# A change to a kernel

A Trainium2 kernel in raw Bass. Each change is traced through the code before it is run; then its result is given, and at the end why.

## The inputs

The reference program's inputs, by name, type and shape:

~~~text
L0_attn_hidden_states: float32 [8, 512, 128]
L0_attn_in_proj_w: float32 [512, 128]
L0_attn_conv_w: float32 [256, 1, 4]
L0_attn_conv_b: float32 [256]
L0_attn_x_proj_w: float32 [96, 256]
L0_attn_dt_proj_w: float32 [256, 64]
L0_attn_dt_proj_b: float32 [256]
L0_attn_dt_ln_w: float32 [64]
L0_attn_b_ln_w: float32 [16]
L0_attn_c_ln_w: float32 [16]
L0_attn_A_log: float32 [256, 16]
L0_attn_D: float32 [256]
L0_attn_out_proj_w: float32 [128, 256]
L0_ffn_gate_w: float32 [8, 128]
L0_ffn_gate_b: float32 [8]
L0_ffn_expert_bias: float32 [8]
L0_ffn_w1: float32 [8, 128, 512]
L0_ffn_b1: float32 [8, 512]
L0_ffn_w2: float32 [8, 512, 128]
L0_ffn_b2: float32 [8, 128]
L1_attn_Wq: float32 [128, 128]
L1_attn_bq: float32 [128]
L1_attn_Wk: float32 [128, 128]
L1_attn_bk: float32 [128]
L1_attn_Wv: float32 [128, 128]
L1_attn_bv: float32 [128]
L1_attn_Wo: float32 [128, 128]
L1_attn_bo: float32 [128]
L1_ffn_w_gate: int32 [384, 128]
L1_ffn_w_up: int32 [384, 128]
L1_ffn_w_down: int32 [128, 384]
~~~

## The kernel

This version passes the check below. Parts that the changes do not touch are left out, as marked.

~~~python
from contextlib import ExitStack
import numpy as np
import concourse.bass as bass
from concourse import mybir
F32 = mybir.dt.float32
BF16 = mybir.dt.bfloat16
I32 = mybir.dt.int32
U32 = mybir.dt.uint32
ALU = mybir.AluOpType
ACT = mybir.ActivationFunctionType
AX_X = mybir.AxisListType.X
P = 128
B, L, H = 8, 512, 128
NT = L // P
I, N, R, KC = 256, 16, 64, 4
NH = I // P
E, FF = 8, 512
FC = FF // P
HEADS, HD = 16, 8
WIN = 32
GQ = 32
G = L // GQ
KW = GQ + 2 * WIN
RG = 4
HID = 384
HC = HID // P
# ... lines 27 to 29 left out
XW = R + 2 * N
TT = B * NT
MG = 4
NM = -(-(TT + E - 1) // MG) * MG
PACK = {}
_at = 0
for _name, _width in (("in_proj", 2 * I), ("x_proj", NH * XW), ("out_proj", NH * H), ("dt_proj", I),
# ... lines 37 to 39 left out
                      ("expert_b", E), ("ident", P), ("band", 3 * KW), ("heads", RG),
# ... lines 41 to 43 left out
PACK_W = _at
ROUTE_SLOTS, ROUTE_TILES = 22, 25
RING = 4
MOE_BANKS = 3
WX_RING = 5
WX_B1, WX_W2, WX_B2 = FF, FF + FC, FF + FC + FC * H
WX = WX_B2 + H
CONSTS, FFN_CONSTS = 19, 21
# ... lines 52 to 78 stand in the diff
LAST_AT = {0: [("v2", 0), ("v3", 0)], 3: [("avg", 0), ("attnT", 0)], 4: [("fin", 0), ("y_out", 0)], 6: [("fg", 0), ("fs", 0), ("fu", 0), ("fh", 0)], 8: [("fg", 1), ("fs", 1), ("fu", 1), ("fh", 1)], 10: [("fg", 2), ("fs", 2), ("fu", 2), ("fh", 2)],
           12: [("ffn_down", 0)], 13: [("proj", 0), ("proj", 1)],
           16: [("proj", 2), ("y_last", 2), ("values", G - 3), ("own", G - 4), ("own", G - 3)],
           18: [("values", G - 1), ("own", G - 2), ("own", G - 1), ("proj", 3), ("y_last", 3)]}
LAG = {"pre": -1, "scan": 0, "attn": 1, "late": 2, "finish": 2}
def plan():
    def of(kind, slot):
        for lane, at in (("late", slot + SLOTS), ("attn", slot)):
            for g in range(G):
                begin = ATTN_AT + 1 * g // 1
                if at == begin + {"scores": 0, "exp": 1, "values": 2}[kind] and (kind != "values" or g == G - 1):
                    yield lane, g
    slots = []
    for slot in range(SLOTS):
        units = []
# ... lines 94 to 100 stand in the diff
        if n is not None:
            units.append(("scan", "step", n))
        units += MID.get(slot, [])
        if n is not None:
            units.append(("scan", "product", n))
        units += [(lane, "averages", g) for lane, g in of("values", slot)]
        units += [("scan", "sum", m) for m in range(N - 1) if STEP_AT[m] + SUM_LAG == slot]
        units += [(lane, "rowmax", g) for lane, g in of("scores", slot)]
        units += [(lane, "turn", g) for lane, g in of("exp", slot)]
        units += REST.get(slot, [])
        if n is not None:
            units.append(("scan", "spread", n))
        slots.append(units)
    return slots
PLAN_AT = plan()
PLAN = [unit for units in PLAN_AT for unit in units]
def last_turn():
    a, f = B - 1, B - 2
    out = [("y_end", 0, a), ("rdT", 0, f), ("gated", 0, a), ("yT", 0, a)]
    out += [(name, 0, a) for name in ("out", "x1", "ln_a", "ln_b", "q", "k", "v0", "v1")]
    for t in range(G + 3):
        if 1 <= t <= G:
            out.append(("exp", t - 1, a))
        if t < G:
            out.append(("scores", t, a))
        if 2 <= t < G + 2:
            out += [("scale", t - 2, a), ("turn", t - 2, a)]
        if O_LAST <= t < G:
            out.append(("own", t - O_LAST, a))
        if t < G:
            out.append(("rowmax", t, a))
        out += [(name, k, f if name in ("avg", "attnT", "fin", "y_out") else a) for name, k in LAST_AT.get(t, [])]
# ... lines 133 to 135 left out
def early():
    at = {}
    def put(turn, slot, *units):
        at.setdefault((turn, slot), []).extend(units)
    for k in range(B):
# ... lines 141 to 145 left out
        if k > 0:
            put(-1, k, ("gate", k - 1))
    put(-1, B, ("gate", B - 1))
# ... lines 149 to 153 left out
    for m in range(NM + 2):
        slot = MOE_AT + m * (SLOTS - MOE_AT) // (NM + 2)
        if m >= 2:
            put(0, slot, ("add", m - 2))
        if m + 1 < NM:
            put(0, slot, ("xt", m + 1))
        if m < NM:
            put(0, slot, ("up", m))
        if 1 <= m <= NM:
            put(0, slot, ("down", m - 1))
    put(1, 0, ("clear", 0), ("slots", 0), *[("rows", j) for j in range(NT)])
    return at
# ... lines 166 to 173 stand in the diff
    return {"scores": [f"s{k}"], "turn": [f"pT{k}"], "fg": [f"gate{k}"], "fu": [f"up{k}"], "ln_b": ["xnT"], "yT": ["yT0", "yT1"],
# ... lines 175 to 181 stand in the diff
L1_ORDER = [(turn - LAG[lane], key) for turn in range(1, B) for lane, name, k in PLAN
            if lane in ("attn", "late", "finish") and 0 <= turn - LAG[lane] for key in keys(name, k)]
L1_ORDER += [(b, key) for name, k, b in LAST for key in keys(name, k)]
L1_AT = {use: i for i, use in enumerate(L1_ORDER)}
assert len(L1_AT) == len(L1_ORDER)
def l1_bank(b, key):
    if b == B - 1:
        return LAST_BANK[key]
    return 5 if (b, key) == (B - 2, "fin") else L1_BANK[key]
# ... lines 191 to 197 stand in the diff
def program(nc, hidden, pack, wx_d, ffn_d, xn_d, xs_d, ys_d, bc_d, rd_d, out):
    ctx = ExitStack()
    with ctx:
        def sb(name, shape, dt=F32):
            return ctx.enter_context(nc.sbuf_tensor(name, shape, dt))
        def bank(name):
            return ctx.enter_context(nc.psum_tensor(name, [P, 512], F32))
        def sem(name):
            return ctx.enter_context(nc.semaphore(name))
        pk = sb("pk", [P, PACK_W])
        def pc(name, rows=P):
            a, z = PACK[name]
            return pk[0:rows, a:z]
        ffn = sb("ffn", [P, 3, HID])
        identb = sb("identb", [P, P], BF16)
        bandb = sb("bandb", [P, 3, RG, KW], BF16)
# ... lines 214 to 219 left out
        q_scale = sb("q_scale", [P, RG])
        q_bias = sb("q_bias", [P, RG])
# ... lines 222 to 236 left out
        xnT = sb("xnT", [P, L + KC - 1])
        u = sb("u", [P, NH, L])
        xsq = sb("xsq", [P, NT, XW])
        ss = sb("ss", [P, NT, 3])
        ms = sb("ms", [P, NT, 3])
        rr = sb("rr", [P, NT, 3])
        xdr = sb("xdr", [P, NT, XW])
        xdn = sb("xdn", [P, NT, XW])
        dtT = sb("dtT", [XW, L])
# ... lines 246 to 248 left out
        dw_all = sb("dw", [P, NH, L])
        tg = sb("tg", [P, NH, L])
        dt = [sb(f"dt{k}", [P, NH, L])[:] for k in range(2)]
        dtu = [sb(f"dtu{k}", [P, NH, L])[:] for k in range(2)]
# ... lines 253 to 256 left out
        dab, de, dw, dln = z[0][:], z[1][:], dw_all[:], tg[:]
        yg = dtu
# ... lines 259 to 295 left out
        rden = sb("rden", [P, RG, G])
        rdenT = sb("rdenT", [RG * G, 4, GQ])
        o_all = sb("o_all", [P, 4, G, GQ])
        fth = sb("fth", [P, L])
        fsg = sb("fsg", [P, L])
        fh = sb("fh", [P, HC, L])
        ffn_i = fh[:, :, 0:HID].bitcast(I32)
        attnT = fsg
        y_out = sb("y_out", [P, NT, H])
# ... lines 305 to 315 left out
        a_flat = o_all[:].rearrange("p h g q -> p (h g q)")
# ... lines 317 to 320 left out
        h_T = [fh[:, k, :] for k in range(MOE_BANKS)]
        o_own = fth
        o_last = hst[0][:, 0, :]
        k_flat_b = rbuf[:, 1, :]
        rd_rows = y_out[:].rearrange("p j d -> p (j d)")
        ys = [y_out[:], fsg[:].rearrange("p (j d) -> p j d", d=H)]
# ... lines 327 to 346 left out
        s_full1 = sem("work_l1_full")
# ... lines 348 to 390 left out
        s_own, s_rdst, s_rdin = sem("own_head_rows_in"), sem("rden_stored"), sem("rden_rows_in")
        s_avg, s_attnT = sem("averages_ready"), sem("attnT_ready")
        block = ctx.enter_context(nc.Block())
        def seq(dram, b):
            if isinstance(b, int):
                return dram[b, :, :].rearrange("(j p) d -> p j d", p=P)
            return dram[bass.ds(b, 1), :, :].rearrange("o (j p) d -> p (o j) d", p=P)
        def tiles(dram, i):
            if isinstance(i, int):
                return dram[i, :, :, :].rearrange("j p d -> p j d")
            return dram[bass.ds(i, 1), :, :, :].rearrange("o j p d -> p (o j) d")
        def full0(eng, b, key):
# ... lines 403 to 413 stand in the diff
            return banks[l1_bank(b, key)]
        def free1(b, key):
            return s_free1[l1_bank(b, key)]
        def full1(eng, b, key):
# ... lines 418 to 428 stand in the diff
        def take1_after(eng, b, key, *read):
            take1(eng, b, key)
            for r in read:
                done1(eng, b, r)
        def before(eng, s, n):
            if isinstance(n, int) and n <= 0:
                return
            eng.wait_ge(s, n)
        def iterations(eng, body):
            for it in range(-1, B + 2):
                body(it, it % 2)
        def units(it):
# ... lines 441 to 443 left out
            for slot in range(SLOTS if it < B else 0):
                for lane, name, k in PLAN_AT[slot]:
                    b = it - LAG[lane]
                    if name in ("slots", "rows") and b == 0:
                        b = B
                    if not isinstance(b, int) or 0 <= b < B:
                        yield name, k, b, LAG[lane] % 2
                if isinstance(it, int):
                    for name, k in EARLY_AT.get((it, slot), []):
                        yield name, k, 0, 0
        @block.sync
        def _(sp):
# ... lines 456 to 463 left out
            def weights(m):
                e = sp.value_load(tile_e[0:1, m:m + 1], min_val=0, max_val=E - 1)
                sp.dma_start(wx[m % WX_RING], wx_d[:, bass.ds(e, 1), :].rearrange("p o c -> p (o c)")).then_inc(
# ... lines 467 to 495 left out
                    if k + WX_RING < NM or k % MG == MG - 1:
                        sp.wait_ge(s_myc, k + 1)
                    if k + WX_RING < NM:
                        weights(k + WX_RING)
                    if k % MG == MG - 1:
                        sp.dma_start(tiles(ys_d, r), ys[r % 2]).then_inc(s_yst[r % 2], 16)
            def bc_rows(b, n):
# ... lines 503 to 523 stand in the diff
                    early(name, k)
                    if name == "dtT":
                        done0(sp, b, "dtT")
                        sp.dma_start(bc_d[b], dtT[R:XW, :]).then_inc(s_bcd, 16)
                    if name == "start":
                        sp.wait_ge(s_bcd, b * 16 + 16)
                        for n in range(RING - 1):
# ... lines 531 to 546 stand in the diff
                        for r in range(RG):
                            q = slice(32 * r, 32 * r + 32)
                            sp.dma_start(kT[q, r, WIN:WIN + L], k_flat_b[q, :]).then_inc(s_kin, 16)
                    if name == "y_out":
                        done1(sp, b, "fin")
                        sp.dma_start(seq(out, b), y_out[:]).then_inc(s_out, 16)
                    if name == "y_last":
                        j = slice(0, 3) if k == 2 else slice(3, 4)
                        sp.wait_ge(s_ylast, k - 1)
                        sp.dma_start(seq(out, b)[:, j, :], y_out[:, j, :]).then_inc(s_out, 16)
                    if name == "slots":
                        done1(sp, b - 1, "out")
# ... lines 559 to 565 left out
        def _(dve):
# ... lines 567 to 569 left out
            v.memset(xnT[:], 0.0).then_inc(s_const, 1)
# ... lines 571 to 598 left out
            v.scalar_tensor_tensor(w_k, w_k, 0.5, pc("in_proj")[:, 0:I].unsqueeze(1).to_broadcast([P, KC, I]),
# ... lines 600 to 603 left out
            for k in range(3):
                q = slice(32 * k, 32 * k + 1)
# ... lines 606 to 614 left out
            v.tensor_copy(bandb[:], pc("band").rearrange("p (v k) -> p v k", v=3).unsqueeze(2)
                          .to_broadcast([P, 3, RG, KW])).then_inc(s_const, 1)
# ... lines 617 to 620 left out
            v.tensor_scalar(q_scale[:], pc("heads"), float(HD) ** -0.5, None, ALU.mult).then_inc(s_const, 1)
            v.tensor_scalar(q_bias[:], pc("heads"), pc("bq"), float(HD) ** -0.5, ALU.mult, ALU.mult).then_inc(s_const, 1)
# ... lines 623 to 727 left out
            def pre(name, b, par):
# ... lines 729 to 740 left out
                elif name == "ss":
                    dve.wait_ge(s_xsq, b + 1)
                    for k, (a, w) in enumerate(((0, R), (R, N), (R + N, N))):
                        v.tensor_reduce(ss[:, :, k], xsq[:, :, a:a + w], AX_X, ALU.add).then_inc(s_ss, 1)
                    dve.wait_ge(s_ss, b * 6 + 3)
                    for k, w in enumerate((R, N, N)):
                        v.tensor_scalar(ms[:, :, k], ss[:, :, k], 1.0 / w, RMS_EPS, ALU.mult, ALU.add).then_inc(s_ss, 1)
# ... lines 748 to 760 left out
                elif name == "dw":
                    dve.wait_ge(s_de, b + 1)
                    v.tensor_scalar(dw, de, 1.0, None, ALU.add).then_inc(s_dw, 1)
                    dve.wait_ge(s_dw, b + 1)
                    v.scalar_tensor_tensor(dc[:], dw, -1.0, de, ALU.add, ALU.subtract).then_inc(s_dc, 1)
                elif name == "dt":
                    dve.wait_ge(s_dc, b * 2 + 1)
                    dve.wait_ge(s_dln, b + 1)
                    v.tensor_tensor(dc[:], dln, dc[:], ALU.subtract).then_inc(s_dc, 1)
                    dve.wait_ge(s_dc, b * 2 + 2)
                    done0(dve, b, "dtp1")
                    v.tensor_tensor(dt[par], dc[:], drl, ALU.add).then_inc(s_dt, 1)
                elif name == "dtu":
                    dve.wait_ge(s_dt, b + 1)
                    done0(dve, b, "hs1")
                    if not isinstance(b, int) or b >= 2:
                        full1(dve, b - 2, "out")
                    v.tensor_tensor(dtu[par], dt[par], u[:], ALU.mult).then_inc(s_dtu, 1)
                elif name == "start":
                    times_b(0, b, par)
            def own_head(g, b):
                if g < G - O_LAST:
                    key, a = f"s{g + O_LAST}", O_AT
                else:
                    key, a = ("oK" if g < G - 2 else "oL"), g % 2 * P
# ... lines 786 to 795 left out
            def layer1(name, k, b, par):
                if name == "gated":
                    dve.wait_ge(s_ys, b * (N + 1) + N + 1)
                    for h in range(NH):
                        v.tensor_tensor(dtu[par][:, h, :], y_bank[h][:], sg[par][:, h, :], ALU.mult).then_inc(s_yg, 1)
                elif name == "x1":
# ... lines 802 to 805 left out
                elif name == "ln_a":
                    done1(dve, b, "out")
# ... lines 808 to 817 left out
                elif name == "k" and b == B - 1:
                    full1(dve, b, name)
                    full1(dve, b - 1, "oL")
                    for r in range(RG):
                        q = slice(32 * r, 32 * r + 32)
                        last = v.tensor_scalar(kT[q, r, WIN:WIN + L], w1k(b, name)[q, :], pc("bk")[q, :], None, ALU.add)
                    last.then_inc(free1(b, name), 1)
                elif name in ("v2", "v3") and b == B - 1:
                    j = int(name[1:])
                    full1(dve, b, name)
                    v.tensor_copy(vw[:, 4 * j:4 * j + 4, :, :],
                                  w1k(b, name)[0:KW, :].rearrange("p (g r d) -> p g r d", g=4, r=RG)).then_inc(free1(b, name), 1)
                elif name == "scale":
                    done1(dve, b, f"s{k}")
                    if k == 0:
                        full1(dve, b - 1, "rdT")
                    v.reciprocal(rden[:, :, k], den[:, :, k]).then_inc(s_rden, 1)
                    dve.wait_ge(s_rden, b + k + 1)
                    v.tensor_tensor(pexp[k % 2][:], pexp[k % 2][:], rden[:, :, k:k + 1].to_broadcast([P, RG, KW]),
# ... lines 837 to 839 left out
                elif name == "y_last":
                    before(dve, s_out, b * 16)
                    full1(dve, b, f"fin{k}")
                    j = slice(0, 3) if k == 2 else slice(3, 4)
                    n = 3 if k == 2 else 1
                    v.tensor_tensor(y_out[:, j, :], x1r[par][:, j, :],
                                    w1k(b, f"fin{k}")[:, 0:n * H].rearrange("p (j d) -> p j d", d=H), ALU.add).then_inc(s_ylast, 1)
                elif name == "rowmax":
                    full1(dve, b, f"s{k}")
                    v.tensor_reduce(nmax[:, k, :], w1k(b, f"s{k}")[:, 0:RG * KW].rearrange("p (r k) -> p r k", r=RG),
                                    AX_X, ALU.max, negate=True).then_inc(s_nmax, 1)
                elif name == "rden":
                    done1(dve, b, f"s{G - 1}")
                    if not isinstance(b, int) or b >= 1:
                        full1(dve, b - 1, "rdT")
                    v.reciprocal(rden[:], den[:]).then_inc(s_rden, 1)
                elif name == "fs":
                    dve.wait_ge(s_fth, b * HC + k + 1)
                    v.scalar_tensor_tensor(fsg[:], fth[:], 1.0, w1k(b, f"gate{k}")[:], ALU.add,
                                           ALU.mult).then_inc(free1(b, f"gate{k}"), 1)
                elif name == "fh":
                    full1(dve, b, f"up{k}")
                    done1(dve, b, f"gate{k}")
                    v.tensor_tensor(fh[:, k, :], fsg[:], w1k(b, f"up{k}")[:], ALU.mult).then_inc(free1(b, f"up{k}"), 1)
                elif name == "y_out":
                    before(dve, s_out, b * 16)
                    full1(dve, b, "fin")
                    v.tensor_tensor(y_out[:], x1r[par][:], w1k(b, "fin")[:].rearrange("p (j d) -> p j d", d=H),
                                    ALU.add).then_inc(free1(b, "fin"), 1)
            def body(it, par):
                for name, k, b, odd in units(it):
                    if isinstance(it, int):
# ... lines 872 to 876 left out
                    elif name == "slots":
                        before(dve, s_moe, b * 16 * NT)
                        v.tensor_tensor(slot_b[:], slot_f[:, 4 * b:4 * b + 4] if isinstance(b, int) else
                                        slot_f[:, bass.ds(b * 4, 4)],
                                        one[:].to_broadcast([P, NT]), ALU.mult).then_inc(s_slot, 1)
                    else:
                        pre(name, b, 1 - par)
# ... lines 884 to 886 left out
        def _(act):
# ... lines 888 to 891 left out
            def early(name, k):
# ... lines 893 to 900 left out
                elif name == "up":
# ... lines 902 to 904 left out
                    for c in range(FC):
                        q = slice(c * P, (c + 1) * P)
# ... lines 907 to 916 left out
            def pre(name, b, par):
                if name == "xnT":
                    full0(act, b, name)
                    s.copy(xnT[:, 1:1 + L], bank0[:]).then_inc(s_free0, 1)
                elif name in ("th0", "th1"):
# ... lines 922 to 924 left out
                elif name in ("zg0", "zg1"):
# ... lines 926 to 929 left out
                elif name == "xdbl":
# ... lines 931 to 934 left out
                elif name == "dtT":
                    full0(act, b, name)
                    before(act, s_bcd, b * 16)
                    s.copy(dtT[:], bank0[0:XW, :]).then_inc(s_free0, 1)
                elif name in ("dtp0", "dtp1"):
                    h = int(name[3:])
                    full0(act, b, name)
                    s.activation(dab[:, h, :], bank0[:], ACT.Abs, bias=pc("dt_b")[:, h:h + 1]).then_inc(s_dab, 1)
                elif name == "de":
# ... lines 944 to 949 stand in the diff
                elif name == "start":
                    decays(0, b, par)
            def layer1(name, k, b, par):
                if name == "yT":
                    for h in range(NH):
                        full1(act, b, f"yT{h}")
                        s.copy(dtu[par][:, h, :], w1k(b, f"yT{h}")[:]).then_inc(free1(b, f"yT{h}"), 1)
                elif name == "ln_b":
# ... lines 958 to 961 left out
                    full1(act, b, "xnT")
                    s.copy(xn1T[:, WIN:WIN + L], w1k(b, "xnT")[:]).then_inc(free1(b, "xnT"), 1)
                elif name == "q":
                    full1(act, b, name)
                    q = w1k(b, name)[:].rearrange("p (g q) -> p g q", q=GQ)
                    for r in range(RG):
# ... lines 968 to 974 left out
                elif name in ("v0", "v1") or (name in ("v2", "v3") and b < B - 1):
                    j = int(name[1:])
                    full1(act, b, name)
                    s.copy(vw[:, 4 * j:4 * j + 4, :, :],
                           w1k(b, name)[0:KW, :].rearrange("p (g r d) -> p g r d", g=4, r=RG)).then_inc(free1(b, name), 1)
                elif name == "exp":
                    act.wait_ge(s_nmax, b * G + k + 1)
                    if k >= 2:
                        full1(act, b, f"pT{k - 2}")
                    elif not isinstance(b, int) or b >= 1:
                        full1(act, b - 1, f"pT{G - 2 + k}")
                    if k == 0:
                        before(act, s_rden, b)
                    for r in range(RG):
                        last = s.activation(pexp[k % 2][:, r, :], w1k(b, f"s{k}")[:, r * KW:(r + 1) * KW], ACT.Exp,
                                            bias=nmax[:, k, r:r + 1], accum_out=den[:, r, k:k + 1])
                        if b < B - 1:
                            last.then_inc(s_pexp if r < RG - 1 or k >= O_LAG else free1(b, f"s{k}"), 1)
                    if b == B - 1:
                        last.then_inc(free1(b, f"s{k}"), 1)
                    elif k >= O_LAG:
                        if k == O_LAG:
                            before(act, s_own, b * 256)
                        s.copy(o_all[:, :, k - O_LAG, :],
                               w1k(b, f"s{k}")[:, O_AT:O_AT + P].rearrange("p (h q) -> p h q", h=4)).then_inc(free1(b, f"s{k}"), 1)
                elif name == "turn":
                    full1(act, b, f"pT{k}")
                    s.copy(pT[k % 4][:], w1k(b, f"pT{k}")[0:KW, :]).then_inc(free1(b, f"pT{k}"), 1)
# ... lines 1003 to 1010 stand in the diff
                           w1k(b, "oL")[:, 0:O_LAG * P].rearrange("p (g h q) -> p g h q", g=O_LAG, h=4)).then_inc(free1(b, "oL"), 1)
                elif name == "rdT":
                    full1(act, b, name)
                    before(act, s_rdst, b * 64)
                    s.copy(rdenT[:].rearrange("p h q -> p (h q)"), w1k(b, name)[0:RG * G, 0:P]).then_inc(free1(b, name), 1)
                elif name == "attnT":
                    act.wait_ge(s_avg, b + 1)
                    done1(act, b, f"up{HC - 1}")
                    s.activation(attnT[:], fth[:], ACT.Identity, bias=pc("bv")).then_inc(s_attnT, 1)
            def body(it, par):
                for name, k, b, odd in units(it):
                    if isinstance(it, int):
# ... lines 1023 to 1026 left out
                    else:
                        pre(name, b, 1 - par)
# ... lines 1029 to 1031 left out
        def _(pool):
            g_ = nc.gpsimd
            g_.memset(rbuf[:], 0.0).then_inc(s_constp, 1)
            def zero_slots():
                pool.wait_ge(s_constp, 1)
                pool.dma_start(xs_d.rearrange("i j p d -> (i j p d)").rearrange("(q r n) -> q r n", q=P, n=L),
                               rbuf[:, 0:1, :].to_broadcast([P, NM * H // L, L])).then_inc(s_zero, 16)
            pool.wait_ge(s_const, 1)
            def early(name, k):
# ... lines 1041 to 1048 left out
                elif name == "scatter":
                    pool.wait_ge(s_route, ROUTE_SLOTS)
                    for t in range(TT):
                        g_.indirect_dma_start(xs_d.rearrange("i j p d -> (i j p) d"),
                                              bass.IndirectOffsetOnAxis(ap=slot_u[:, t:t + 1], axis=0),
# ... lines 1054 to 1057 left out
            def rows(j, b):
# ... lines 1059 to 1065 left out
                g_.indirect_dma_start(x_res[:, j, :], None, ys_d.rearrange("i j p d -> (i j p) d"),
                                      bass.IndirectOffsetOnAxis(ap=slot_b[:, j:j + 1], axis=0),
                                      compute_op=ALU.add).then_inc(s_moe, 16)
            def bc(b):
                done0(pool, b, "xdbl")
                if not isinstance(b, int) or b >= 1:
                    full0(pool, b - 1, "dtT")
                g_.tensor_tensor(xdn[:], xdr[:], pc("ln_row").unsqueeze(1).to_broadcast([P, NT, XW]),
                                 ALU.mult).then_inc(s_bc3, 1)
            def times_c(b, n):
# ... lines 1076 to 1078 left out
                g_.tensor_tensor(hc[n % 2][:], hst[n % 2][:], bcr[n % RING][:, 1:2, :].to_broadcast([P, NH, L]),
                                 ALU.mult).then_inc(s_hc, 1)
            def body(it, par):
                for name, k, b, odd in units(it):
                    if isinstance(it, int):
# ... lines 1084 to 1086 left out
                    elif name == "rows":
                        rows(k, b)
                    elif name == "avg":
                        pool.wait_ge(s_own, b * 256 + 256)
                        pool.wait_ge(s_rdin, b * 16 + 16)
                        g_.tensor_tensor(fth[:], fth[:], rd_rows, ALU.mult).then_inc(s_avg, 1)
                    elif name == "ss":
# ... lines 1094 to 1106 left out
        def _(pe):
# ... lines 1108 to 1168 left out
            def pre(name, b, par):
# ... lines 1170 to 1219 left out
            def layer1(name, k, b, par):
                if name == "y_end":
                    sum_y(b, N - 1)
                elif name == "yT":
# ... lines 1224 to 1228 left out
                    for h in range(NH):
# ... lines 1230 to 1232 left out
                        for j in range(NT):
                            q = slice(j * P, (j + 1) * P)
                            last = t.transpose(w1k(b, key)[:, q], dtu[par][:, h, q], ident)
                        last.then_inc(s_full1, 1)
                elif name == "out":
                    take1(pe, b, name)
                    for h in range(NH):
                        done1(pe, b, f"yT{h}")
                    for j in range(NT):
                        q = slice(j * P, (j + 1) * P)
                        for h in range(NH):
                            last = t.matmul(w1k(b, name)[:, q], dtu[par][:, h, q], pc("out_proj")[:, h * P:(h + 1) * P],
                                            start=(h == 0), stop=(h == NH - 1))
                    last.then_inc(s_full1, 1)
                elif name == "ln_b":
                    take1(pe, b, "xnT")
                    for j in range(NT):
                        pe.wait_ge(s_xn1, b * NT + j + 1)
                        last = t.transpose(w1k(b, "xnT")[:, j * P:(j + 1) * P], xn1[:, j, :], ident)
                    last.then_inc(s_full1, 1)
                elif name in ("q", "k"):
                    take1_after(pe, b, name, "xnT")
                    t.matmul(w1k(b, name)[:], pc("w" + name), xn1T[:, WIN:WIN + L], start=True,
                             stop=True).then_inc(s_full1, 1)
                elif name in ("v0", "v1", "v2", "v3"):
# ... lines 1258 to 1264 left out
                elif name == "scores":
                    key = f"s{k}"
                    if k == 0:
                        done1(pe, b, "q")
                        if b < B - 1:
                            pe.wait_ge(s_kin, b * 64 + 64)
                        else:
                            done1(pe, b, "k")
                    take1(pe, b, key)
                    v = 0 if k == 0 else (2 if k == G - 1 else 1)
                    t.matmul(w1k(b, key)[:, 0:RG * KW], identb[:], bandb[:, v, :, :].rearrange("p r k -> p (r k)"),
                             start=True, stop=False)
                    last = t.matmul(w1k(b, key)[:, 0:RG * KW], qbd[:, k, :, :].rearrange("p h q -> p (h q)"),
# ... lines 1278 to 1282 left out
                elif name == "turn":
# ... lines 1284 to 1287 left out
                    for r in range(RG):
                        if b == B - 1:
                            pass
                        elif r < RG - 1 or k >= O_LAG:
                            pe.wait_ge(s_pexp, b * PEXP_N + k * RG - min(k, O_LAG) + r + 1)
                        else:
                            done1(pe, b, f"s{k}")
                        last = t.transpose(w1k(b, key)[0:KW, r * P:(r + 1) * P], pexp[k % 2][:, r, :], ident)
                    last.then_inc(s_full1, 1)
                elif name == "values":
                    key = keys(name, k)[0]
                    first = k - 1 if b == B - 1 else G - O_LAG
                    take1(pe, b, key)
                    for g in range(first, k + 1):
                        last = values(g, b, key, (g - first) * P)
                    last.then_inc(s_full1, 1)
# ... lines 1304 to 1311 stand in the diff
                    take1(pe, b, name)
                    pe.wait_ge(s_rden, b + 1)
                    t.transpose(w1k(b, name)[0:RG * G, 0:P], rden[:].rearrange("p r g -> p (r g)"), ident).then_inc(s_full1, 1)
                elif name == "ffn_down":
                    for key, a, n in (("fin2", 0, 3), ("fin3", 3, 1)):
                        take1(pe, b, key)
                        for c in range(HC):
                            done1(pe, b, f"up{c}")
                        t.matmul(w1k(b, key)[:, 0:n * H].rearrange("p (j d) -> p j d", d=H), onesb[0:96, :],
                                 bias_rows[:].unsqueeze(1).to_broadcast([96, n, H]), start=True, stop=False)
                        for j in range(n):
                            q = slice((a + j) * P, (a + j + 1) * P)
                            for c in range(HC):
                                t.matmul(w1k(b, key)[:, j * P:(j + 1) * P], fh[:, c, q], ffn[:, 2, c * P:(c + 1) * P],
# ... lines 1326 to 1333 left out
                elif name == "fin":
                    take1_after(pe, b, name, *[f"up{c}" for c in range(HC)])
                    if isinstance(b, int) and b == 0:
                        pe.wait_ge(s_bias, 9)
                    t.matmul(w1k(b, name)[:].rearrange("p (j d) -> p j d", d=H), onesb[0:96, :],
                             bias_rows[:].unsqueeze(1).to_broadcast([96, NT, H]), start=True, stop=False)
                    for j in range(NT):
                        q = slice(j * P, (j + 1) * P)
                        for c in range(HC):
                            t.matmul(w1k(b, name)[:, q], fh[:, c, q], ffn[:, 2, c * P:(c + 1) * P], start=False, stop=False)
                    pe.wait_ge(s_attnT, b + 1)
                    for j in range(NT):
                        q = slice(j * P, (j + 1) * P)
                        last = t.matmul(w1k(b, name)[:, q], attnT[:, q], pc("wo"), start=False, stop=(j == NT - 1))
                    last.then_inc(s_full1, 1)
            def body(it, par):
                for name, k, b, odd in units(it):
                    if isinstance(it, int):
# ... lines 1352 to 1356 left out
                    else:
                        pre(name, b, 1 - par)
                        layer1(name, k, b, (par + odd) % 2)
            iterations(pe, body)
def kernel(**inputs):
# ... lines 1362 to 1367 left out
    def rows(m):
        return np.concatenate([m, np.zeros((P - m.shape[0], m.shape[1]), m.dtype)], axis=0)
    def spread(m):
# ... lines 1371 to 1375 left out
    parts = {
        "in_proj": a["L0_attn_in_proj_w"].T, "x_proj": cols(a["L0_attn_x_proj_w"].T),
        "out_proj": cols(a["L0_attn_out_proj_w"].T), "dt_proj": rows(a["L0_attn_dt_proj_w"].T),
        "wq": a["L1_attn_Wq"], "wk": a["L1_attn_Wk"], "wv": a["L1_attn_Wv"], "wo": a["L1_attn_Wo"],
        "conv_row": spread(a["L0_attn_conv_w"].reshape(I, KC).T), "conv_b": spread(a["L0_attn_conv_b"]),
# ... lines 1381 to 1383 left out
        "bv": a["L1_attn_bv"].reshape(H, 1), "bo_row": spread(a["L1_attn_bo"]),
        "ln_row": spread(ln_row),
        "gate_b": spread(a["L0_ffn_gate_b"]), "expert_b": spread(a["L0_ffn_expert_bias"]),
        "ident": np.eye(P, dtype=f),
        "band": np.concatenate(band, axis=1), "heads": (np.arange(P)[:, None] % 32 // HD == np.arange(RG)).astype(f),
        "expert_no": spread(np.arange(E, dtype=f)), "rms_n": spread(np.array([1 / R, 1 / N, 1 / N], f)),
        "below": np.triu(np.ones((P, P), f), 1), "tile_at": spread(np.arange(NM, dtype=f) * P),
# ... lines 1391 to 1409 left out
    rd_d = nc.dram_tensor("rd_d", (B, RG, 4, G, GQ), F32, kind="Internal").ap()
# ... lines 1411 to 1413 left out
~~~

## The check

Each version is built for the chip and then run in the instruction-level simulator with its race detector on. The run must end, and the outputs must be finite and agree with the reference within bounds. A version can fail by a data race, a semaphore race, a deadlock, NaN or inf, wrong values, a read of memory that it has not written, or a refusal by the build. The simulator fills memory that was never written with NaN and refuses most reads of bytes that still belong to an earlier tile.

## Change 1, to the kernel above

~~~diff
--- before.py
+++ after.py
@@ -52,27 +52,26 @@
 DVE_C = 4
 MOE_AT = 4
 SLOTS = 28
-ATTN_AT = 10
-STEP_AT = (0, 1, 3, 4, 6, 8, 10, 12, 14, 16, 17, 19, 21, 22, 24, 26)
+ATTN_AT = 7
+STEP_AT = (0, 1, 2, 3, 4, 5, 6, 8, 10, 12, 14, 16, 18, 20, 23, 25)
 EDGE = [("attn", "y_end"), ("finish", "rdT"), ("pre", "xnT"), ("attn", "gated"), ("attn", "yT"), ("scan", "init"), ("attn", "out"), ("pre", "hs0")]
-HEAD = {11: [("pre", "sg0", 0)], 12: [("pre", "sg1", 0)], 15: [("pre", "drl0", 0)], 16: [("pre", "drl1", 0)],
-        18: [("attn", "fs", 0)], 19: [("attn", "fh", 0)], 20: [("attn", "fs", 1)], 21: [("attn", "fh", 1)],
-        22: [("attn", "fs", 2)], 23: [("attn", "fh", 2)]}
-MID = {3: [("scan", "slots", 0)], 8: [("pre", "ss", 0)], 19: [("pre", "dw", 0)], 24: [("pre", "dt", 0)], 26: [("pre", "dtu", 0)]}
-REST = {1: [("attn", "x1", 0)],
-        2: [("attn", "ln_a", 0), ("pre", "th0", 0), ("pre", "u0", 0)],
-        3: [("attn", "ln_b", 0), ("pre", "hs1", 0)],
-        4: [("pre", "th1", 0), ("pre", "u1", 0), ("attn", "q", 0), ("attn", "k", 0)],
-        5: [("attn", "v0", 0), ("attn", "v1", 0), ("finish", "avg", 0), ("scan", "rows", 0)],
-        6: [("attn", "v2", 0)],
-        7: [("finish", "fin", 0), ("finish", "attnT", 0), ("attn", "v3", 0), ("pre", "xdbl", 0), ("scan", "rows", 1)],
-        8: [("finish", "y_out", 0)],
-        9: [("pre", "xdr", 0), ("pre", "bc", 0), ("scan", "rows", 2)],
-        10: [("pre", "zg0", 0)], 11: [("pre", "zg1", 0), ("scan", "rows", 3)],
-        13: [("pre", "dtT", 0)], 14: [("pre", "dtp0", 0)], 15: [("pre", "dtp1", 0)],
-        17: [("pre", "de", 0), ("attn", "fg", 0)], 18: [("attn", "fu", 0)], 19: [("attn", "fg", 1)],
-        20: [("attn", "fu", 1)], 21: [("attn", "fg", 2)], 22: [("attn", "fu", 2)],
-        23: [("pre", "dln", 0)], 27: [("attn", "rden", 0), ("pre", "start", 0)]}
+MID = {3: [("scan", "slots", 0)], 8: [("pre", "ss", 0)], 20: [("pre", "dw", 0)], 23: [("pre", "dt", 0)], 25: [("pre", "dtu", 0)]}
+REST = {1: [("attn", "x1", 0), ("attn", "ln_a", 0)],
+        2: [("pre", "th0", 0), ("pre", "u0", 0), ("attn", "ln_b", 0)],
+        3: [("attn", "q", 0), ("attn", "k", 0), ("pre", "hs1", 0)],
+        4: [("attn", "kin", 0), ("pre", "th1", 0), ("pre", "u1", 0), ("attn", "v0", 0), ("attn", "v1", 0)],
+        5: [("pre", "xdbl", 0), ("finish", "avg", 0), ("attn", "v2", 0)],
+        6: [("finish", "fin", 0), ("finish", "attnT", 0), ("attn", "v3", 0)],
+        7: [("finish", "y_out", 0)],
+        9: [("pre", "xdr", 0), ("pre", "bc", 0), ("scan", "rows", 0)],
+        10: [("pre", "zg0", 0)], 11: [("pre", "sg0", 0), ("scan", "rows", 1)],
+        12: [("pre", "zg1", 0)], 13: [("pre", "sg1", 0), ("pre", "dtT", 0), ("scan", "rows", 2)],
+        15: [("pre", "dtp0", 0), ("scan", "rows", 3)], 16: [("pre", "drl0", 0)], 17: [("pre", "dtp1", 0)],
+        18: [("pre", "drl1", 0), ("pre", "de", 0), ("pre", "ln_set", 0)], 21: [("pre", "dln", 0)],
+        24: [("attn", "fg", 0), ("attn", "fu", 0)],
+        25: [("attn", "fs", 0), ("attn", "fh", 0), ("attn", "fg", 1), ("attn", "fu", 1)],
+        26: [("attn", "fs", 1), ("attn", "fh", 1), ("attn", "fg", 2), ("attn", "fu", 2)],
+        27: [("attn", "fs", 2), ("attn", "fh", 2), ("attn", "rden", 0), ("pre", "start", 0)]}
 O_LAG = 3
 SUM_LAG = 2
 O_LAST = 4
@@ -94,7 +93,6 @@
         n = STEP_AT.index(slot) if slot in STEP_AT else None
         if slot == 0:
             units += [(lane, name, 0) for lane, name in EDGE]
-        units += HEAD.get(slot, [])
         units += [(lane, "exp", g) for lane, g in of("exp", slot)]
         units += [(lane, "values", g) for lane, g in of("values", slot)]
         units += [(lane, "scores", g) for lane, g in of("scores", slot)]
@@ -166,8 +164,6 @@
 EARLY_AT = early()
 L0_USES = [n for lane, n, k in PLAN if lane == "pre" and n in ("xnT", "hs0", "hs1", "zg0", "zg1",
                                                                 "xdbl", "dtT", "dtp0", "dtp1")]
-BANK0 = [(lane, n + str(k) if lane == "attn" else n) for lane, n, k in PLAN
-         if n in ("fg", "fu") or (lane == "pre" and n in L0_USES)]
 def keys(name, k):
     if name in ("out", "q", "k", "v0", "v1", "v2", "v3", "rdT", "fin"):
         return [name]
@@ -175,7 +171,7 @@
             "values": ["oL" if k == G - 1 else "oK"], "proj": [f"fin{k}"] if k >= 2 else []}.get(name, [])
 L1_BANK = {"yT0": 1, "yT1": 2, "out": 0, "xnT": 1, "q": 0, "k": 1, "v0": 2, "v1": 0, "v2": 1, "v3": 2, "rdT": 2, "fin": 0,
            **{f"s{k}": k % 2 for k in range(G)}, **{f"pT{k}": 2 for k in range(G)},
-           "oL": 0, **{f"gate{k}": 5 for k in range(HC)}, **{f"up{k}": 5 for k in range(HC)}}
+           "oL": 0, "gate0": 1, "up0": 2, "gate1": 0, "up1": 1, "gate2": 2, "up2": 0}
 LAST_BANK = {"yT0": 1, "yT1": 2, "out": 0, "xnT": 1, "q": 3, "k": 4, "v0": 2, "v1": 6, "v2": 7, "v3": 5,
              **{f"s{k}": (0, 1, 3, 4)[k % 4] for k in range(G)}, **{f"pT{k}": (2, 6)[k % 2] for k in range(G)},
              "oK": 0, "oL": 1, **{f"gate{k}": 5 for k in range(HC)}, **{f"up{k}": 7 for k in range(HC)}, "fin2": 5, "fin3": 7}
@@ -191,7 +187,6 @@
 def l1_before(b, key, bank=None):
     return sum(bank is None or l1_bank(*use) == bank for use in L1_ORDER[:L1_AT[b, key]])
 L0_N = len(L0_USES)
-FFN_KEY = {f"{n}{k}": f"{key}{k}" for n, key in (("fg", "gate"), ("fu", "up")) for k in range(HC)}
 O_AT = RG * KW
 PEXP_N = G * RG - O_LAG
 assert L0_N == 9
@@ -403,11 +398,6 @@
             eng.wait_ge(s_full0, b * L0_N + L0_USES.index(key) + 1)
         def take0(eng, b, key):
             before(eng, s_free0, b * L0_N + L0_USES.index(key))
-            at = BANK0.index(("pre", key))
-            lane, last = BANK0[at - 1]
-            a = b - LAG["attn"] + LAG["pre"] - (at == 0)
-            if lane == "attn" and 0 <= a < B:
-                done1(eng, a, FFN_KEY[last])
         def done0(eng, b, key):
             eng.wait_ge(s_free0, b * L0_N + L0_USES.index(key) + 1)
         def w1k(b, key):
@@ -418,11 +408,6 @@
             eng.wait_ge(s_full1, l1_before(b, key) + 1)
         def take1(eng, b, key):
             before(eng, free1(b, key), l1_before(b, key, l1_bank(b, key)))
-        def pre_done(eng, b, name):
-            lane, last = BANK0[BANK0.index(("attn", name)) - 1]
-            a = b + LAG["attn"] - LAG["pre"]
-            if lane == "pre" and a < B:
-                done0(eng, a, last)
         def done1(eng, b, key):
             if b >= 0:
                 eng.wait_ge(free1(b, key), l1_before(b, key, l1_bank(b, key)) + 1)
@@ -503,21 +488,20 @@
                 before(sp, s_hc, b * N + n - RING + 1)
                 rows = bc_d[b:b + 1].rearrange("o (k n) t -> o n k t", k=2)
                 sp.dma_start(bcr[n % RING][:], rows[:, n, :, :].to_broadcast([P, 2, L])).then_inc(s_bcr[n % RING], 16)
-            def own_heads(b):
-                done1(sp, b, f"gate{HC - 1}")
-                done1(sp, b, "oL")
-                for r in range(RG):
-                    for h in range(4):
-                        q = slice(32 * r + HD * h, 32 * r + HD * h + HD)
-                        sp.dma_start(o_own[q, :], o_all[q, h, :, :].rearrange("p g q -> p (g q)")).then_inc(s_own, 16)
+            def own_head_rows(b, r):
+                if r == 0:
+                    done1(sp, b, f"gate{HC - 1}")
+                    done1(sp, b, "oL")
+                for h in range(4):
+                    q = slice(32 * r + HD * h, 32 * r + HD * h + HD)
+                    sp.dma_start(o_own[q, :], o_all[q, h, :, :].rearrange("p g q -> p (g q)")).then_inc(s_own, 16)
+            def averages_of(b):
                 done1(sp, b, "rdT")
                 for r in range(RG):
-                    rows = rd_d[b, r] if isinstance(b, int) else rd_d[bass.ds(b, 1), r].rearrange("o h g q -> (o h) g q")
-                    sp.dma_start(rows.rearrange("h g q -> g h q"), rdenT[r * G:(r + 1) * G, :, :]).then_inc(s_rdst, 16)
+                    sp.dma_start(rd_d[b, r].rearrange("h g q -> g h q"), rdenT[r * G:(r + 1) * G, :, :]).then_inc(s_rdst, 16)
                 sp.wait_ge(s_rdst, b * 64 + 64)
                 before(sp, s_out, b * 16)
-                rows = rd_d[b:b + 1] if isinstance(b, int) else rd_d[bass.ds(b, 1)]
-                sp.dma_start(rd_rows, rows.rearrange("o r h g q -> (o r h) (g q)").unsqueeze(1).to_broadcast(
+                sp.dma_start(rd_rows, rd_d[b:b + 1].rearrange("o r h g q -> (o r h) (g q)").unsqueeze(1).to_broadcast(
                     [RG * 4, HD, L])).then_inc(s_rdin, 16)
             def body(it, par):
                 for name, k, b, odd in units(it):
@@ -531,16 +515,20 @@
                             bc_rows(b, n)
                     if name == "spread" and k + RING - 1 < N:
                         bc_rows(b, k + RING - 1)
-                    if name == "spread" and k == 0 and b >= 2:
-                        own_heads(b - 2)
+                    if name == "spread" and k < RG and b >= 2:
+                        own_head_rows(b - 2, k)
+                        if k == RG - 1:
+                            averages_of(b - 2)
                     if name == "xnT" and (not isinstance(b, int) or b + 1 < B):
                         full0(sp, b, "xnT")
                         sp.wait_ge(s_xast[b + 1], 16)
                         sp.dma_start(x_in[:], seq(xn_d, b + 1)).then_inc(s_xin, 16)
                     if name == "rdT":
                         if b == B - 2:
-                            own_heads(b)
-                    if name == "k" and b < B - 1:
+                            for r in range(RG):
+                                own_head_rows(b, r)
+                            averages_of(b)
+                    if name == "kin":
                         if b == 0:
                             sp.wait_ge(s_clear, 1)
                         done1(sp, b, "k")
@@ -944,6 +932,8 @@
                     act.wait_ge(s_dab, b * NH + NH)
                     done0(act, b, "hs1")
                     s.activation(de, dab, ACT.Exp, scale=-1.0).then_inc(s_de, 1)
+                elif name == "ln_set":
+                    s.preload_act_table_set("natural_log_exp_and_others")
                 elif name == "dln":
                     act.wait_ge(s_dw, b + 1)
                     s.activation(dln, dw, ACT.Ln).then_inc(s_dln, 1)
@@ -1003,8 +993,6 @@
                 elif name == "fg":
                     full1(act, b, f"gate{k}")
                     s.activation(fth[:], w1k(b, f"gate{k}")[:], ACT.Tanh).then_inc(s_fth, 1)
-                    if k == HC - 1 and b < B - 1:
-                        s.preload_act_table_set("natural_log_exp_and_others")
                 elif name == "averages":
                     full1(act, b, "oL")
                     s.copy(o_all[:, :, G - O_LAG:G, :].rearrange("p h g q -> p g h q"),
@@ -1304,8 +1292,6 @@
                 elif name in ("fg", "fu"):
                     key, j = (f"gate{k}", 0) if name == "fg" else (f"up{k}", 1)
                     take1(pe, b, key)
-                    if b < B - 1:
-                        pre_done(pe, b, f"{name}{k}")
                     t.matmul(w1k(b, key)[:], ffn[:, j, k * P:(k + 1) * P], xn1T[:, WIN:WIN + L], start=True,
                              stop=True).then_inc(s_full1, 1)
                 elif name == "rdT":
~~~

### Trace

1. Hunks in order.
 - Schedule tables: `ATTN_AT` 10→7, new `STEP_AT`, `HEAD` gone, `MID`/`REST` rewritten. fg/fu/fs/fh sit at slots 24–27; new units `kin` and `ln_set`; rows 0–3 at 9, 11, 13, 15; y_out at 7.
 - `plan()` drops `HEAD`; `BANK0` dropped.
 - `L1_BANK`: gate0=1, up0=2, gate1=0, up1=1, gate2=2, up2=0, all formerly 5.
 - `FFN_KEY`, the cross-wait in `take0`, and `pre_done` removed.
 - SP: `own_heads` split into `own_head_rows(b, r)` and `averages_of(b)`; key loads move from unit `k` to `kin`.
 - ACT: the table preload moves from fg to `ln_set`.
 - PE: the `pre_done` call is removed from fg/fu.

2. Attention slots. Scores g is at slot 7+g (7..22), exp and turn at 8+g (8..23), and values g=15 at 24 with averages. All fit in 28 slots, so the late lane yields nothing. STEP_AT has 16 entries, the last at 25. Sum 14 falls at 23+2=25, which exists.

3. Removed handshakes. Is bank 5 still shared between layer 0 and layer 1 in the steady turns? gate/up were the layer-1 keys on 5 for b<7; now none is. The remaining uses of 5 are in the last turn (`"v3": 5`, `gate`, `fin2`, and `(B - 2, "fin")`). The last pre unit is for b=7 at it=6. The last turn's PE work follows the scan of b=7, whose `dt` waits `done0(dve, b, "dtp1")`. The bank list itself is left out; no fault follows from printed lines.

4. SP split. Four r times four h times 16 gives 256, matching `s_own, b * 256 + 256`. r=0 waits for gate2 and oL of b-2, and r=1..3 follow on the same queue after those waits. STEP_AT[0..3] are slots 0..3, and `averages_of` comes at slot 3, before avg at 5. `done1(sp, b, "rdT")` is served by the ACT copy in slot 0 of the same turn. b=6 is covered by the `rdT` unit in the last turn. These counts agree.

5. `kin` at slot 4 waits `done1(sp, b, "k")` and raises s_kin by 64; scores 0 at slot 7 wait `b * 64 + 64`. It is issued for b=0..6; the last turn uses the DVE writes of `kT` instead. `ln_set` only preloads a table set between `de` and `dln`. Rows later in the turn still precede `x1` of the next turn; the body of `rows` is partly left out.

6. Now the gate/up banks. Bank order at the end of a turn: bank 0: s14, oL, gate1, up2; bank 1: s15, gate0, up1; bank 2: pT15, up0, gate2. PE issues oL, gate0, up0 (slot 24), gate1, up1 (25), gate2, up2 (26). Each `take1` waits for the previous user of its own bank, and this keeps each free semaphore's increments in sequence.

7. The tanh buffer `fth` is a single `[P, L]` tensor. Writer: `s.activation(fth[:], w1k(b, f"gate{k}")[:], ACT.Tanh)` after only `full1(act, b, f"gate{k}")`. Reader: DVE `v.scalar_tensor_tensor(fsg[:], fth[:], 1.0, ...)`, which signals `free1(b, gate k)`. What holds fg1 until fs0 has read? Formerly gate1 took bank 5 after up0 was freed by fh0, after fs0. Now gate1 takes bank 0, freed by ACT's averages copy of oL. Before gate1, PE issued up0 on bank 2, freed by ACT's turn 15. Neither waits for fs0.

8. Other routes from fs0 to fg1: the only increment of fs0 is the freeing of gate0 (bank 1), and the first PE wait for it is up1, which is issued after gate1. PE's sum 14 in slot 25 concerns a product at slot 23; DVE reaches fs0 only after step, dtu and product 15 of slot 25. Any ACT wait on earlier DVE work cannot cover fs0. With b=0 at it=1: fs0 waits s_fth>=1, while fg1 can start as soon as fg0 has ended and gate1 is full. ACT overwrites `fth` while DVE reads it. The Trainium skill describes engines as parallel and ordered only through semaphores. The same holds for fg2 against fs1: gate2 waits for up0 (fh0), and up1 before it waits for fs0; neither waits for fs1. This is an unordered write after read on every turn 1..7. In the last turn all gates share bank 5, so gate1 there waits for fs0.

9. Remaining place: slot 7 and bank 0. `fin` (bank 0) is at slot 6, s0 (bank 0) at slot 7. `take1(pe, b, "s0")` counts fin, which only DVE's `y_out` frees. DVE's slot 7 lists rowmax before `REST`, so `full1(dve, b, "s0")` stands ahead of `y_out`. At it=1 the finish lane has b=-1 and is skipped. At it=2, PE waits for y_out(0) before writing s0 of b=1, and DVE waits for that s0 before y_out(0). The cycle has no exit.

10. Ranking. Two faults are certain from the printed lines. The `fth` conflict arises at it=1, slot 25; the cycle needs it=2, slot 7. A run with the race detector on meets the first earlier, and the accesses should overlap in time as well, since fg1 follows fg0 directly while fs0 is released by that same fg0. A check that looks for cycles before running would name the hang instead. The forecast is a data race on `fth`, with the deadlock as the second candidate.

Verdict before the run: it fails with a data race (chance of passing: 3 in 100).

### Result

The version failed with a data race.

~~~text
RaceCondition: Single-core race (core 0)
WRITE(fth) without proper synchronization with prior op READ(fth) which is DVE instruction #380, but this WRITE is only synchronized with DVE instructions through #376.
Prior Instruction I-2033 : DVE TensorScalarPtr wait:S[ffn_tanh_ready]>=1 out=[dt.float32@fsg_set:[[512, 128], [1, 512]]] in=[dt.float32@fth_set:[[512, 128], [1, 512]], 1, dt.float32@work1_l1_set:[[512, 128], [1, 512]]] op0=AluOpType.add reverse0=False op1=AluOpType.mult reverse1=False apply_transpose=False is_tensor_scalar_addr=False is_scalar_tensor_tensor=True is_tensor_tensor_scan=False negate_second_output=False  update:S[bank1_1_free]++1
Current Instruction I-4468 : ACT Activation wait:S[work_l1_full]>=46 out=[dt.float32@fth_set:[[512, 128], [1, 512]]] in=[dt.float32@work1_set:[[512, 128], [1, 512]], 0, 1, 0] func=ActivationFunctionType.Tanh  update:S[ffn_tanh_ready]++1
~~~

## Trying a fix

Steps 7 and 8 found this race: the READ is `fs` 0 (`ffn_tanh_ready` at 1, freeing bank 1); the WRITE is `fg` 1 (`work_l1_full` at 46, `gate1` of sequence 0). `fg` must wait for the previous gate's release. The slot-7 cycle of step 9 needs `y_out` before `rowmax`.

~~~diff
--- before.py
+++ after.py
@@ -56,5 +56,5 @@
 STEP_AT = (0, 1, 2, 3, 4, 5, 6, 8, 10, 12, 14, 16, 18, 20, 23, 25)
 EDGE = [("attn", "y_end"), ("finish", "rdT"), ("pre", "xnT"), ("attn", "gated"), ("attn", "yT"), ("scan", "init"), ("attn", "out"), ("pre", "hs0")]
-MID = {3: [("scan", "slots", 0)], 8: [("pre", "ss", 0)], 20: [("pre", "dw", 0)], 23: [("pre", "dt", 0)], 25: [("pre", "dtu", 0)]}
+MID = {3: [("scan", "slots", 0)], 7: [("finish", "y_out", 0)], 8: [("pre", "ss", 0)], 20: [("pre", "dw", 0)], 23: [("pre", "dt", 0)], 25: [("pre", "dtu", 0)]}
 REST = {1: [("attn", "x1", 0), ("attn", "ln_a", 0)],
         2: [("pre", "th0", 0), ("pre", "u0", 0), ("attn", "ln_b", 0)],
@@ -63,5 +63,4 @@
         5: [("pre", "xdbl", 0), ("finish", "avg", 0), ("attn", "v2", 0)],
         6: [("finish", "fin", 0), ("finish", "attnT", 0), ("attn", "v3", 0)],
-        7: [("finish", "y_out", 0)],
         9: [("pre", "xdr", 0), ("pre", "bc", 0), ("scan", "rows", 0)],
         10: [("pre", "zg0", 0)], 11: [("pre", "sg0", 0), ("scan", "rows", 1)],
@@ -993,4 +992,6 @@
                 elif name == "fg":
                     full1(act, b, f"gate{k}")
+                    if k > 0:
+                        done1(act, b, f"gate{k - 1}")
                     s.activation(fth[:], w1k(b, f"gate{k}")[:], ACT.Tanh).then_inc(s_fth, 1)
                 elif name == "averages":
~~~

The release of `gate{k-1}` is raised by `fs` after its read of `fth`, so `fg` k cannot overwrite early. DVE reaches that `fs` without needing `fg` k, so the wait closes no cycle. In `MID`, `y_out` precedes `rowmax` and frees bank 0 for `s0`. Bank order and counts stay, because `y_out` has no key. The remaining risk is a later fault in turns 2 to 7 that rests on left-out lines; a pass is likely. Chance of passing: 82 in 100.

The patched version failed with a data race.

~~~text
RaceCondition: Single-core race (core 0)
WRITE(fsg) without proper synchronization with prior op READ(fsg) which is DVE instruction #381, but this WRITE is only synchronized with DVE instructions through #380.
Prior Instruction I-2036 : DVE TensorTensor wait:S[bank1_1_free]>=13 out=[dt.float32@fh_set:[[1536, 128], [1, 512]]] in=[dt.float32@fsg_set:[[512, 128], [1, 512]], dt.float32@more_set:[[512, 128], [1, 512]]] op=AluOpType.mult  update:S[bank1_2_free]++1
[cut]
~~~

### A second try, on top of the first

The first patch closed the `fth` race; a second fault that it hid now shows. Instruction #381 is `fh` 0: it reads `fsg` after `bank1_1_free` reaches 13 (`gate0`) and frees `up0` through `bank1_2_free`. The current instruction is cut; by the code it is `fs` 1. Its `s_fth` wait leads through `fg` 1 to `done1` on `gate0`, hence only to #380, `fs` 0. The detector wants this DVE write ordered by a semaphore even after a DVE read. Formerly `gate1`, sharing bank 5 with `up0`, waited for `fh` 0; the change to `L1_BANK` removed that. A repair must put `fs` k after `fh` k-1. Waiting for `up{k-1}` in `fg` does this through `s_fth` and still protects `fth`, because `fh` k-1 itself waits for `gate{k-1}`.

~~~diff
--- before.py
+++ after.py
@@ -993,5 +993,5 @@
                     full1(act, b, f"gate{k}")
                     if k > 0:
-                        done1(act, b, f"gate{k - 1}")
+                        done1(act, b, f"up{k - 1}")
                     s.activation(fth[:], w1k(b, f"gate{k}")[:], ACT.Tanh).then_inc(s_fth, 1)
                 elif name == "averages":
~~~

Each `fg` after the first now follows the previous `fh`, so both `fth` and `fsg` are handed on in order. DVE reaches `fh` k-1 before `fs` k, and its `up` matmul needs no later `fg`, so no cycle arises. Across sequences, `attnT` already waits for `up2` before the next `fg` 0. Bank counts are unchanged. The first run of the finish lane under this schedule remains the risk. Chance of passing: 82 in 100.

The patched version passed the check.

The pass confirms that waiting for `up{k-1}` in `fg` orders both `fth` and `fsg`; it was not run on a chip. No run shows that a chip needs the order of `fsg`, whose two accesses by the code both stand in DVE's queue. A Tanh now cannot overlap the preceding `fh`, which `fth` alone does not require. `done1` on `gate{k-1}` in `fg` and on `up{k-1}` in `fs` would, by the code, give both orders and keep that overlap. The move of `y_out` was not tested alone. The first try placed the remaining risk in turns 2 to 7 and in left-out lines; the `fsg` race lay in turn 1 and follows from printed lines.

## Why change 1 failed

Two rules decide it. Engines run in parallel and only semaphores order them (the Trainium skill's architecture overview), so DVE's read of `fth` must reach ACT's next Tanh through a wait. The second message shows that the check asks the same of a read and a later write of `fsg`, although by the code both are DVE's. Before the change, bank 5 gave both orders in sequences 0 to 6: a gate waited for the preceding `fh`. A chip could overwrite `fth` under DVE's read; this was not run.

The trace in hindsight. Steps 7 and 8 decided the first fault and hold. The trace followed `fth` but not `fsg`, which lost its order through the same bank move; the second run showed that.

Step 3 rests in part on the left-out bank list, and step 10's "fg1 follows fg0 directly" on left-out ACT scan units. With the `fsg` race, step 10's two faults were not the whole list.

Step 9's deadlock recounts correctly from the code, but no run reached it. The patched version puts `y_out` in `MID` at slot 7, ahead of `rowmax`, so DVE frees `fin`'s bank before it waits for s0.

To carry over. When a change gives PSUM keys new banks, list every SBUF buffer whose reuse was ordered through the old bank's release chain, here `fth` between ACT's Tanh and DVE's `fs`, and also `fsg` between `fh` and the next `fs` on one engine, and find for each a chain of waits that still gives that order. Then recheck that no bank's next user waits on a release which its own reader must reach later in its queue.
